# A change to a kernel

A Trainium2 kernel in Tile for eight cores. Each change is traced through the code before it is run; then its result is given, and at the end why.

## The inputs

From the reference program:

~~~python
kernel_name = 'mk_seq_postln_d1_jaxref_r8_d7400a'
~~~

The reference program's inputs, by name, type and shape, before any split over the cores:

~~~text
L0_attn_x: bfloat16 [4, 512, 128]
L0_attn_qkv_w: bfloat16 [384, 128]
L0_attn_qkv_b: bfloat16 [384]
L0_attn_fc_w: bfloat16 [128, 128]
L0_attn_fc_b: bfloat16 [128]
L0_ffn_w1_w: bfloat16 [512, 128]
L0_ffn_w1_s: bfloat16 [512]
L0_ffn_w2_w: bfloat16 [512, 128]
L0_ffn_w2_s: bfloat16 [512]
L0_ffn_h1_w: bfloat16 [512, 512]
L0_ffn_h1_s: bfloat16 [512]
L0_ffn_h2_w: bfloat16 [512, 512]
L0_ffn_h2_s: bfloat16 [512]
L0_ffn_w3_w: bfloat16 [128, 512]
L0_ffn_w3_s: bfloat16 [128]
~~~

## The kernel

This version passes the check below. Lines that stand in the diff are not repeated here, as marked.

~~~python
import math
import concourse.bass as bass
import concourse.tile as tile
from concourse import mybir
from concourse.libnrt import ArmIdentity
from concourse.kernels.custom_comms.operand import get_peer_info
AF = mybir.ActivationFunctionType
OP = mybir.AluOpType
AX = mybir.AxisListType
ENG = mybir.EngineType
F32 = mybir.dt.float32
BF = mybir.dt.bfloat16
SCALE = 8 ** -0.5
EPS = 1e-5
SHIFT = 70.0
ARMS = 128
def input_shard_spec():
    return {"L0_attn_x": (("core_a", "core_b"), None, None)}
def _rank_addr(arm, r):
    want = arm.logical - arm.logical % 8 + r
    for k in range(ARMS):
        a = ArmIdentity(k, n=ARMS)
        if a.logical == want and a.pa.rid == arm.pa.rid:
            return a.pa
    raise ValueError(want)
def kernel(tc, ins, outs):
    nc = tc.nc
# ... lines 28 to 370 stand in the diff
~~~

## The check

Each version is built for the chip and then run in the instruction-level simulator with its race detector on. The run must end, and the outputs must be finite and agree with the reference within bounds. A version can fail by a data race, a semaphore race, a deadlock, NaN or inf, wrong values, a read of memory that it has not written, or a refusal by the build. The simulator fills memory that was never written with NaN and refuses most reads of bytes that still belong to an earlier tile. Tile gives a tile its slot at its first write; tiles of one tag take their slots in the order in which the code first writes them, while other ready work may be reordered; a deadlock over slots is found when the kernel is built.

## Change 1, to the kernel above

~~~diff
--- before.py
+++ after.py
@@ -28,343 +28,416 @@
     out = outs[0]
     with tc.sbuf_pool(name="cst", bufs=1) as cst, tc.sbuf_pool(name="wrk", bufs=2) as wrk, \
             tc.psum_pool(name="ps", bufs=2) as ps, tc.sbuf_pool(name="pp", bufs=3) as pp:
-        every = cst.tile([128, 8, 2, 128], BF, name="every")
-        mine = [cst.tile([128, 128], BF, name=f"mine{t}") for t in range(2)]
-        nc.vector.memset(every[:], 0.0)
-        with tc.collective(replica_groups=[list(range(8))], shared_outs=[every[:]], sems=2) as cc:
-            with tc.manual_schedule(engines={ENG.PE, ENG.Activation}):
-                _body(tc, nc, ins, cst, wrk, ps, pp, every, mine, cc)
-        outv = out[:, :, :].flatten_outer_dims() if hasattr(out, "flatten_outer_dims") else None
+        order = {ENG.PE, ENG.Activation, ENG.DVE, ENG.Pool, ENG.SP}
+        k = _Kernel(tc, nc, ins, cst, wrk, ps, pp)
+        with tc.manual_schedule(engines=order):
+            k.start()
+        with tc.collective(replica_groups=[list(range(8))], shared_outs=[k.every[:]], sems=2) as cc:
+            k.cc = cc
+            with tc.manual_schedule(engines=order):
+                k.main()
         o2 = out[:, :, :].rearrange("b (r p t) e -> p (b r) t e", r=2, p=128)
-        nc.sync.dma_start(out=o2, in_=every[:])
-def _body(tc, nc, ins, cst, wrk, ps, pp, every, mine, cc):
-    x = ins["L0_attn_x"]
-    def ld(eng, shape, name, src):
-        t = cst.tile(shape, BF, name=name)
+        nc.sync.dma_start(out=o2, in_=k.every[:])
+class _Kernel:
+    def __init__(self, tc, nc, ins, cst, wrk, ps, pp):
+        self.tc, self.nc, self.ins, self.cst, self.wrk, self.ps, self.pp = tc, nc, ins, cst, wrk, ps, pp
+    def c(self, shape, name, dt=BF):
+        return self.cst.tile(shape, dt, name=name)
+    def ld(self, eng, shape, name, src):
+        t = self.c(shape, name)
         eng.dma_start(out=t[:], in_=src)
         return t
-    xk = ld(nc.sync, [128, 2, 2, 128], "xk", x[0, :, :].rearrange("(h p t) d -> p h t d", h=2, p=128))
-    wn = ld(nc.scalar, [128, 3, 128], "wn", ins["L0_attn_qkv_w"][:, :].rearrange("(c p) d -> p c d", p=128))
-    brow0 = ld(nc.sync, [1, 384], "brow0", ins["L0_attn_qkv_b"].rearrange("(o e) -> o e", o=1))
-    vb = cst.tile([128, 1], BF, name="vb")
-    nc.sync.dma_start(out=vb[:], in_=ins["L0_attn_qkv_b"].rearrange("(h s j) -> h j s", s=3, j=8)[:, :, 2])
-    fcw = ld(nc.sync, [128, 128], "fcw", ins["L0_attn_fc_w"][:, :])
-    col = lambda n: ins[n].rearrange("(p o) -> p o", p=128)
-    fcb = ld(nc.sync, [128, 1], "fcb", col("L0_attn_fc_b"))
-    wv4 = lambda n: ins[n][:, :].rearrange("(p c) d -> p c d", c=4)
-    w1n = ld(nc.sync, [128, 4, 128], "w1n", wv4("L0_ffn_w1_w"))
-    s1 = ld(nc.sync, [128, 4], "s1", col("L0_ffn_w1_s"))
-    w2n = ld(nc.sync, [128, 4, 128], "w2n", wv4("L0_ffn_w2_w"))
-    s2 = ld(nc.sync, [128, 4], "s2", col("L0_ffn_w2_s"))
-    h1n = ld(nc.sync, [128, 4, 512], "h1n", wv4("L0_ffn_h1_w"))
-    sh1 = ld(nc.sync, [128, 4], "sh1", col("L0_ffn_h1_s"))
-    h2n = ld(nc.sync, [128, 4, 512], "h2n", wv4("L0_ffn_h2_w"))
-    sh2 = ld(nc.sync, [128, 4], "sh2", col("L0_ffn_h2_s"))
-    w3n = ld(nc.sync, [128, 512], "w3n", ins["L0_ffn_w3_w"][:, :])
-    s3 = ld(nc.sync, [128, 1], "s3", col("L0_ffn_w3_s"))
-    nc.scalar.preload_act_table_set("natural_log_exp_and_others")
-    g = nc.gpsimd
-    ident = cst.tile([128, 128], BF, name="ident")
-    g.memset(ident[:], 0.0)
-    g.affine_select(out=ident[:], in_=ident[:], compare_op=OP.not_equal, fill=1.0, base=0,
-                    pattern=[[-1, 128]], channel_multiplier=1)
-    hm = cst.tile([128, 4, 2], F32, name="hm")
-    g.memset(hm[:], 1.0)
-    g.affine_select(out=hm[:], in_=hm[:], compare_op=OP.is_ge, fill=0.0, base=0,
-                    pattern=[[-32, 4], [-8, 2]], channel_multiplier=1)
-    g.affine_select(out=hm[:], in_=hm[:], compare_op=OP.is_ge, fill=0.0, base=7,
-                    pattern=[[32, 4], [8, 2]], channel_multiplier=-1)
-    spr = cst.tile([128, 4, 2], F32, name="spr")
-    g.memset(spr[:], 0.0)
-    g.affine_select(out=spr[:], in_=spr[:], compare_op=OP.not_equal, fill=1.0, base=-16,
-                    pattern=[[-32, 4], [-1, 2]], channel_multiplier=1)
-    wTp = cst.tile([128, 2, 8, 32], BF, name="wTp")
-    g.memset(wTp[:], 0.0)
-    bpad = cst.tile([1, 2, 8, 32], BF, name="bpad")
-    g.memset(bpad[:], 0.0)
-    g.memset(bpad[:, 1, :, 16:18], -1.0)
-    one1 = cst.tile([1, 512], BF, name="one1")
-    g.memset(one1[:], 1.0)
-    selN = cst.tile([128, 4, 32], BF, name="selN")
-    g.memset(selN[:], 0.0)
-    g.tensor_copy(selN[:, :, 16:18], hm[:])
-    tiny = cst.tile([128, 1], F32, name="tiny")
-    g.memset(tiny[:], 1e-30)
-    for i in range(2):
-        g.tensor_copy(bpad[:, i, :, 0:16].rearrange("o h (a j) -> o h a j", a=2),
-                      brow0[:].rearrange("o (h a s j) -> o s h a j", a=2, s=3, j=8)[:, i])
-    vaug = cst.tile([128, 4, 16, 9], BF, name="vaug")
-    g.memset(vaug[:, :, :, 8:9], 1.0)
-    eps = cst.tile([128, 1], F32, name="eps")
-    g.memset(eps[:], EPS)
-    nhalf = cst.tile([128, 1], F32, name="nhalf")
-    g.memset(nhalf[:], -0.5)
-    onesd = cst.tile([128, 128], BF, name="onesd")
-    g.memset(onesd[:], 1.0 / 128)
-    cen = cst.tile([128, 128], BF, name="cen")
-    g.tensor_scalar(cen[:], ident[:], 1.0 / 128, None, op0=OP.subtract)
-    cen2 = cst.tile([128, 128], BF, name="cen2")
-    g.tensor_scalar(cen2[:], cen[:], 2.0, None, op0=OP.mult)
-    msk = cst.tile([128, 2], F32, name="msk")
-    nc.vector.tensor_reduce(out=msk[:], in_=hm[:].rearrange("p g j -> p j g"), axis=AX.X, op=OP.add)
-    nc.vector.tensor_scalar(msk[:], msk[:], SCALE, None, op0=OP.mult)
-    m1 = cst.tile([128, 2], F32, name="m1")
-    nc.vector.tensor_reduce(out=m1[:], in_=spr[:].rearrange("p g j -> p j g"), axis=AX.X, op=OP.add)
-    off = cst.tile([128, 2], F32, name="off")
-    nc.vector.tensor_scalar(off[:], m1[:], -SHIFT, None, op0=OP.mult)
-    rb = cst.tile([128, 1], F32, name="rb")
-    nc.vector.tensor_scalar(rb[:], m1[:, 0:1], m1[:, 1:2], 1.0, op0=OP.add, op1=OP.subtract)
-    nc.vector.tensor_scalar(rb[:], rb[:], 200.0, math.log(SCALE), op0=OP.mult, op1=OP.add)
-    hb = nc.tensor.partition_id() % 2
-    xp = ps.tile([128, 512], BF, name="xp", tag="m")
-    for i in range(4):
-        nc.tensor.transpose(xp[:, i * 128:(i + 1) * 128], xk[:, i // 2, i % 2, :], ident[:])
-    xT = cst.tile([128, 512], BF, name="xT")
-    nc.vector.tensor_copy(xT[:], xp[:])
-    wp = ps.tile([128, 384], BF, name="wp", tag="m")
-    for i in range(3):
-        nc.tensor.transpose(wp[:, i * 128:(i + 1) * 128], wn[:, i, :], ident[:])
-    wpv = wp[:].rearrange("d (h a s j) -> d s h a j", a=2, s=3, j=8)
-    nc.vector.tensor_copy(wTp[:, 1, :, 0:16].rearrange("d h (a j) -> d h a j", a=2), wpv[:, 1])
-    nc.scalar.copy(wTp[:, 0, :, 0:16].rearrange("d h (a j) -> d h a j", a=2), wpv[:, 0])
-    wTv = cst.tile([128, 128], BF, name="wTv")
-    nc.scalar.copy(wTv[:].rearrange("d (h j) -> d h j", j=8), wp[:].rearrange("d (h s j) -> d s h j", s=3, j=8)[:, 2])
-    kT = [cst.tile([128, 512], BF, name=f"kT{i}") for i in range(2)]
-    qm0 = cst.tile([128, 2, 2, 2, 128], BF, name="qm0")
-    qm = [cst.tile([128, 2, 2, 128], BF, name=f"qmf{i}") for i in range(2)]
-    kq = [ps.tile([128, 2, 512], F32, name=f"kq{i}", tag="s") for i in range(2)]
-    for i in range(2):
-        nc.tensor.matmul(kq[i][:, 0], lhsT=bpad[:, 1, 4 * i:4 * i + 4].rearrange("o g r -> o (g r)"), rhs=one1[:], start=True, stop=False)
-        nc.tensor.matmul(kq[i][:, 1, 0:256], lhsT=bpad[:, 0, 4 * i:4 * i + 4].rearrange("o g r -> o (g r)"), rhs=one1[:, 0:256], start=True, stop=False)
-    for i in range(2):
-        nc.tensor.matmul(kq[i][:, 0], lhsT=wTp[:, 1, 4 * i:4 * i + 4].rearrange("d g r -> d (g r)"), rhs=xT[:], start=False, stop=True)
-        nc.tensor.matmul(kq[i][:, 1, 0:256], lhsT=wTp[:, 0, 4 * i:4 * i + 4].rearrange("d g r -> d (g r)"),
-                         rhs=xT[:, bass.ds(hb * 256, 256)], start=False, stop=True)
-        ksq = wrk.tile([128, 512], BF, name=f"ksq{i}", tag="ksq")
-        nc.scalar.activation(ksq[:], kq[i][:, 0], AF.Square)
-        qsq = wrk.tile([128, 256], BF, name=f"qsq{i}", tag="qsq")
-        nc.scalar.activation(qsq[:], kq[i][:, 1, 0:256], AF.Square)
-        kn = ps.tile([128, 512], F32, name=f"kn{i}", tag="m")
-        nc.tensor.matmul(kn[:], lhsT=selN[:].rearrange("p g r -> p (g r)"), rhs=ksq[:], start=True, stop=True)
-        qn = ps.tile([128, 256], F32, name=f"qn{i}", tag="m")
-        nc.tensor.matmul(qn[:], lhsT=selN[:].rearrange("p g r -> p (g r)"), rhs=qsq[:], start=True, stop=True)
-        nc.vector.tensor_copy(kT[i][:], kq[i][:, 0])
-        k2 = wrk.tile([128, 1], F32, name=f"k2{i}", tag="k2")
-        nc.vector.tensor_reduce(out=k2[:], in_=kn[:], axis=AX.X, op=OP.max)
-        for j in range(2):
-            nc.vector.tensor_scalar(qm0[:, i, :, j], kq[i][:, 1, 0:256].rearrange("p (t q) -> p t q", t=2),
-                                    msk[:, j:j + 1], off[:, j:j + 1], op0=OP.mult, op1=OP.add)
-        lq = wrk.tile([128, 256], F32, name=f"lq{i}", tag="lq")
-        nc.scalar.activation(lq[:], qn[:], AF.Ln, bias=tiny[:], scale=k2[:])
-        ct = wrk.tile([128, 2, 128], BF, name=f"ct{i}", tag="ct")
-        nc.scalar.activation(ct[:].rearrange("p t q -> p (t q)"), lq[:], AF.Exp, bias=rb[:], scale=0.5)
-        for j in range(2):
-            nc.vector.scalar_tensor_tensor(out=qm[i][:, :, j], in0=ct[:], scalar=m1[:, j:j + 1], in1=qm0[:, i, :, j],
-                                           op0=OP.mult, op1=OP.add)
-        if i == 0:
-            vp = ps.tile([128, 4, 16, 8], F32, name="vp", tag="y", bufs=1)
-            for kt in range(4):
-                nc.tensor.matmul(vp[:, kt], lhsT=xT[:, kt * 128:(kt + 1) * 128], rhs=wTv[:], start=True, stop=True)
-            nc.vector.tensor_copy(vaug[:, :, :, 0:8], vp[:])
+    def start(self):
+        nc, ins, g, v = self.nc, self.ins, self.nc.gpsimd, self.nc.vector
+        self.hb = nc.tensor.partition_id() % 2
+        x = ins["L0_attn_x"]
+        self.xk = self.ld(nc.sync, [128, 2, 2, 128], "xk", x[0, :, :].rearrange("(h p t) d -> p h t d", h=2, p=128))
+        self.wn = self.ld(nc.scalar, [128, 3, 128], "wn", ins["L0_attn_qkv_w"][:, :].rearrange("(c p) d -> p c d", p=128))
+        nc.scalar.preload_act_table_set("natural_log_exp_and_others")
+        col = lambda n: ins[n].rearrange("(p o) -> p o", p=128)
+        wv4 = lambda n: ins[n][:, :].rearrange("(p c) d -> p c d", c=4)
+        self.brow0 = self.ld(nc.sync, [1, 384], "brow0", ins["L0_attn_qkv_b"].rearrange("(o e) -> o e", o=1))
+        self.vb = self.c([128, 1], "vb")
+        nc.sync.dma_start(out=self.vb[:], in_=ins["L0_attn_qkv_b"].rearrange("(h s j) -> h j s", s=3, j=8)[:, :, 2])
+        self.fcw = self.ld(nc.sync, [128, 128], "fcw", ins["L0_attn_fc_w"][:, :])
+        self.fcb = self.ld(nc.sync, [128, 1], "fcb", col("L0_attn_fc_b"))
+        self.wsrc, self.ssrc = {}, {}
+        for n, full in (("1", "w1"), ("2", "w2"), ("h1", "h1"), ("h2", "h2")):
+            wide = 512 if n[0] == "h" else 128
+            self.ssrc[n] = self.ld(nc.sync, [128, 4], "s" + n, col(f"L0_ffn_{full}_s"))
+            self.wsrc[n] = self.ld(nc.sync, [128, 4, wide], "n" + n, wv4(f"L0_ffn_{full}_w"))
+        self.ssrc["3"] = self.ld(nc.sync, [128, 1], "s3", col("L0_ffn_w3_s"))
+        self.wsrc["3"] = self.ld(nc.sync, [128, 512], "n3", ins["L0_ffn_w3_w"][:, :])
+        self.zz = self.c([128, 512], "zz")
+        v.memset(self.zz[:], 0.0)
+        self.wTp = self.c([128, 2, 8, 32], "wTp")
+        v.memset(self.wTp[:], 0.0)
+        self.bpad = self.c([1, 2, 8, 32], "bpad")
+        v.memset(self.bpad[:], 0.0)
+        v.memset(self.bpad[:, 1, :, 16:18], -1.0)
+        self.one1 = self.c([1, 128], "one1")
+        v.memset(self.one1[:], 1.0)
+        self.every = self.c([128, 8, 2, 128], "every")
+        v.memset(self.every[:], 0.0)
+        self.mine = [self.c([128, 128], f"mine{t}") for t in range(2)]
+        self.ident = ident = self.c([128, 128], "ident")
+        g.memset(ident[:], 0.0)
+        hm = self.c([128, 4, 2], "hm", F32)
+        g.memset(hm[:], 1.0)
+        spr = self.c([128, 4, 2], "spr", F32)
+        g.memset(spr[:], 0.0)
+        self.selN = self.c([128, 4, 32], "selN")
+        g.memset(self.selN[:], 0.0)
+        g.affine_select(out=ident[:], in_=ident[:], compare_op=OP.not_equal, fill=1.0, base=0,
+                        pattern=[[-1, 128]], channel_multiplier=1)
+        g.affine_select(out=hm[:], in_=hm[:], compare_op=OP.is_ge, fill=0.0, base=0,
+                        pattern=[[-32, 4], [-8, 2]], channel_multiplier=1)
+        g.affine_select(out=hm[:], in_=hm[:], compare_op=OP.is_ge, fill=0.0, base=7,
+                        pattern=[[32, 4], [8, 2]], channel_multiplier=-1)
+        g.affine_select(out=spr[:], in_=spr[:], compare_op=OP.not_equal, fill=1.0, base=-16,
+                        pattern=[[-32, 4], [-1, 2]], channel_multiplier=1)
+        g.tensor_copy(self.selN[:, :, 16:18], hm[:])
+        self.tiny = self.c([128, 1], "tiny", F32)
+        g.memset(self.tiny[:], 1e-30)
+        self.eps = self.c([128, 1], "eps", F32)
+        g.memset(self.eps[:], EPS)
+        self.nhalf = self.c([128, 1], "nhalf", F32)
+        g.memset(self.nhalf[:], -0.5)
+        self.vaug = self.c([128, 4, 16, 9], "vaug")
+        g.memset(self.vaug[:, :, :, 8:9], 1.0)
+        self.onesd = self.c([128, 128], "onesd")
+        g.memset(self.onesd[:], 1.0 / 128)
+        self.msk = self.c([128, 2], "msk", F32)
+        v.tensor_reduce(out=self.msk[:], in_=hm[:].rearrange("p g j -> p j g"), axis=AX.X, op=OP.add)
+        v.tensor_scalar(self.msk[:], self.msk[:], SCALE, None, op0=OP.mult)
+        self.m1 = m1 = self.c([128, 2], "m1", F32)
+        v.tensor_reduce(out=m1[:], in_=spr[:].rearrange("p g j -> p j g"), axis=AX.X, op=OP.add)
+        self.rb = rb = self.c([128, 1], "rb", F32)
+        v.tensor_scalar(rb[:], m1[:, 0:1], m1[:, 1:2], 1.0, op0=OP.add, op1=OP.subtract)
+        v.tensor_scalar(rb[:], rb[:], 200.0, math.log(SCALE), op0=OP.mult, op1=OP.add)
+        self.off = self.c([128, 2], "off", F32)
+        v.tensor_scalar(self.off[:], m1[:], -SHIFT, None, op0=OP.mult)
+    def dummy(self, out, n=512):
+        self.nc.tensor.matmul(out, lhsT=self.zz[:, 0:128], rhs=self.zz[:, 0:n], start=True, stop=True)
+    def main(self):
+        nc, ps, wrk, v, a, pe = self.nc, self.ps, self.wrk, self.nc.vector, self.nc.scalar, self.nc.tensor
+        ident, wTp, vaug = self.ident, self.wTp, self.vaug
+        dm = ps.tile([128, 512], F32, name="dm", tag="y", bufs=1)
+        for _ in range(5):
+            self.dummy(dm[:])
+        xp = ps.tile([128, 512], BF, name="xp", tag="m")
+        for i in range(4):
+            pe.transpose(xp[:, i * 128:(i + 1) * 128], self.xk[:, i // 2, i % 2, :], ident[:])
+        self.xT = xT = self.c([128, 512], "xT")
+        v.tensor_copy(xT[:], xp[:])
+        wp = ps.tile([128, 384], BF, name="wp", tag="m")
+        for i in range(3):
+            pe.transpose(wp[:, i * 128:(i + 1) * 128], self.wn[:, i, :], ident[:])
+        wpv = wp[:].rearrange("d (h a s j) -> d s h a j", a=2, s=3, j=8)
+        v.tensor_copy(wTp[:, 1, :, 0:16].rearrange("d h (a j) -> d h a j", a=2), wpv[:, 1])
+        a.copy(wTp[:, 0, :, 0:16].rearrange("d h (a j) -> d h a j", a=2), wpv[:, 0])
+        for i in range(2):
+            v.tensor_copy(self.bpad[:, i, :, 0:16].rearrange("o h (a j) -> o h a j", a=2),
+                          self.brow0[:].rearrange("o (h a s j) -> o s h a j", a=2, s=3, j=8)[:, i])
+        bc = ps.tile([128, 2, 2], F32, name="bc", tag="o", bufs=1)
+        for i in range(2):
+            for s in range(2):
+                pe.matmul(bc[:, i, s:s + 1], lhsT=self.bpad[:, i, 4 * s:4 * s + 4].rearrange("o g r -> o (g r)"),
+                          rhs=self.one1[:, 0:1], start=True, stop=True)
+        bcol = self.c([128, 2, 2], "bcol", F32)
+        v.tensor_copy(bcol[:], bc[:])
+        offs = self.c([128, 2, 2], "offs", F32)
+        for s in range(2):
+            v.scalar_tensor_tensor(out=offs[:, s], in0=self.msk[:], scalar=bcol[:, 0, s:s + 1], in1=self.off[:],
+                                   op0=OP.mult, op1=OP.add)
+        wTv = self.c([128, 128], "wTv")
+        a.copy(wTv[:].rearrange("d (h j) -> d h j", j=8), wp[:].rearrange("d (h s j) -> d s h j", s=3, j=8)[:, 2])
+        kT = self.kT = [self.c([128, 512], f"kT{i}") for i in range(2)]
+        qm0 = [[self.c([128, 2, 128], f"qz{i}{t}") for t in range(2)] for i in range(2)]
+        qm = self.qm = [[self.c([128, 2, 128], f"qm{i}{t}") for t in range(2)] for i in range(2)]
+        selN = self.selN[:].rearrange("p g r -> p (g r)")
+        kq = [ps.tile([128, 2, 512], F32, name=f"kq{i}", tag="s") for i in range(2)]
+        def proj(i):
+            pe.matmul(kq[i][:, 0], lhsT=wTp[:, 1, 4 * i:4 * i + 4].rearrange("d g r -> d (g r)"), rhs=xT[:], start=True, stop=True)
+            pe.matmul(kq[i][:, 1, 0:256], lhsT=wTp[:, 0, 4 * i:4 * i + 4].rearrange("d g r -> d (g r)"),
+                      rhs=xT[:, bass.ds(self.hb * 256, 256)], start=True, stop=True)
+        def qz(i, t):
+            for j in range(2):
+                v.tensor_scalar(qm0[i][t][:, j], kq[i][:, 1, t * 128:(t + 1) * 128],
+                                self.msk[:, j:j + 1], offs[:, i, j:j + 1], op0=OP.mult, op1=OP.add)
+        def qfin(i, t, ct):
+            for j in range(2):
+                v.scalar_tensor_tensor(out=qm[i][t][:, j], in0=ct, scalar=self.m1[:, j:j + 1], in1=qm0[i][t][:, j],
+                                       op0=OP.mult, op1=OP.add)
+        qsq = [self.c([128, 256], f"qsq{i}") for i in range(2)]
+        ksq = [self.c([128, 512], f"ksq{i}") for i in range(2)]
+        k2 = [self.c([128, 1], f"k2{i}", F32) for i in range(2)]
+        proj(0)
+        a.activation(ksq[0][:], kq[0][:, 0], AF.Square, bias=bcol[:, 1, 0:1])
+        a.activation(qsq[0][:], kq[0][:, 1, 0:256], AF.Square, bias=bcol[:, 0, 0:1])
+        proj(1)
+        qz(0, 0)
+        v.tensor_scalar(kT[0][:], kq[0][:, 0], bcol[:, 1, 0:1], None, op0=OP.add)
+        kn = ps.tile([128, 512], F32, name="kn0", tag="m")
+        pe.matmul(kn[:], lhsT=selN, rhs=ksq[0][:], start=True, stop=True)
+        qn0 = ps.tile([128, 256], F32, name="qn0", tag="m")
+        pe.matmul(qn0[:], lhsT=selN, rhs=qsq[0][:], start=True, stop=True)
+        v.tensor_reduce(out=k2[0][:], in_=kn[:], axis=AX.X, op=OP.max)
+        vp = ps.tile([128, 4, 16, 8], F32, name="vp", tag="y", bufs=1)
+        for kt in range(4):
+            pe.matmul(vp[:, kt], lhsT=xT[:, kt * 128:(kt + 1) * 128], rhs=wTv[:], start=True, stop=True)
+        lq = self.c([128, 128], "lq", F32)
+        a.activation(lq[:], qn0[:, 0:128], AF.Ln, bias=self.tiny[:], scale=k2[0][:])
+        ct = self.c([128, 128], "ct")
+        a.activation(ct[:], lq[:], AF.Exp, bias=self.rb[:], scale=0.5)
+        qz(0, 1)
+        qfin(0, 0, ct[:])
+        v.tensor_scalar(kT[1][:], kq[1][:, 0], bcol[:, 1, 1:2], None, op0=OP.add)
+        a.activation(qsq[1][:], kq[1][:, 1, 0:256], AF.Square, bias=bcol[:, 0, 1:2])
+        nc.gpsimd.tensor_tensor(ksq[1][:], kT[1][:], kT[1][:], op=OP.mult)
+        qz(1, 0)
+        self.consts2()
+        self.S(0)
+        qk = self.c([128, 384], "qk", F32)
+        v.tensor_scalar(qk[:, 0:128], qn0[:, 128:256], k2[0][:], 1e-30, op0=OP.mult, op1=OP.add)
+        self.EX(0)
+        qz(1, 1)
+        self.S(1)
+        v.tensor_copy(vaug[:, :, :, 0:8], vp[:])
+        qn1 = ps.tile([128, 256], F32, name="qn1", tag="m")
+        pe.matmul(qn1[:], lhsT=selN, rhs=qsq[1][:], start=True, stop=True)
+        kn = ps.tile([128, 512], F32, name="kn1", tag="m")
+        pe.matmul(kn[:], lhsT=selN, rhs=ksq[1][:], start=True, stop=True)
+        v.tensor_reduce(out=k2[1][:], in_=kn[:], axis=AX.X, op=OP.max)
+        v.tensor_scalar(qk[:, 128:384], qn1[:], k2[1][:], 1e-30, op0=OP.mult, op1=OP.add)
+        def late_guard():
+            a.activation(qk[:], qk[:], AF.Ln)
+            ctr = self.c([128, 384], "ctr")
+            a.activation(ctr[:], qk[:], AF.Exp, bias=self.rb[:], scale=0.5)
+            qfin(1, 0, ctr[:, 128:256])
+            qfin(0, 1, ctr[:, 0:128])
+            qfin(1, 1, ctr[:, 256:384])
+        h = lambda n, c: (lambda: self.hprep(n, c))
+        fill = {
+            0: [self.fcprep], 1: [lambda: self.wprep12("1", 1.0)], 2: [lambda: self.wprep12("2", 0.5)],
+            3: [h("h1", 0)], 4: [h("h1", 1)], 5: [h("h1", 2)], 6: [h("h1", 3)],
+            7: [h("h2", 0)], 8: [h("h2", 1)], 9: [lambda: self.norm(0), h("h2", 2)],
+            10: [lambda: self.fc(0), h("h2", 3)], 11: [lambda: self.ln1a(0), self.w3prep], 12: [lambda: self.ln1b(0)],
+        }
+        for n in range(16):
+            if n:
+                self.EX(n)
+            if n == 1:
+                late_guard()
+            if n + 2 < 16:
+                self.S(n + 2)
+            self.AV(n)
+            if n < 14:
+                self.dummy_o(n)
+            for f in fill.get(n, []):
+                f()
+        self.norm(1)
+        self.l12(0)
+        self.fc(1)
+        self.ln1a(1)
+        self.ln1b(1)
+        a.preload_act_table_set("gelu_and_others")
+        self.l12(1)
+        g0 = self.glu(0)
+        g1 = self.glu(1)
+        p0 = self.hl(0, "h1", g0)
+        r0 = self.gelu(0, "h1", p0)
+        p1 = self.hl(1, "h1", g1)
+        r1 = self.gelu(1, "h1", p1)
+        p0 = self.hl(0, "h2", r0)
+        r0 = self.gelu(0, "h2", p0)
+        p1 = self.hl(1, "h2", r1)
+        f0 = self.fin(0, r0)
+        r1 = self.gelu(1, "h2", p1)
+        self.ln2(0, f0)
+        self.send(0)
+        f1 = self.fin(1, r1)
+        self.ln2(1, f1)
+        self.send(1)
+    def consts2(self):
+        g, s = self.nc.gpsimd, self
+        s.cen = s.c([128, 128], "cen")
+        g.tensor_scalar(s.cen[:], s.ident[:], 1.0 / 128, None, op0=OP.subtract)
+        s.cen2 = s.c([128, 128], "cen2")
+        g.tensor_scalar(s.cen2[:], s.cen[:], 2.0, None, op0=OP.mult)
+        s.dg, s.wt = {}, {}
+        def diags(n, cs, extra=1.0, base=None):
+            f = s.c([128, cs], f"sf{n}", F32)
+            g.tensor_copy(f[:], s.ssrc[n][:])
+            for k in range(cs):
+                d = s.dg[n, k] = s.c([128, 128], f"dg{n}{k}")
+                g.tensor_scalar(d[:], (base or s.ident)[:], f[:, k:k + 1], extra, op0=OP.mult, op1=OP.mult)
+        diags("1", 4)
+        diags("2", 4, 0.5)
+        diags("h1", 4)
+        diags("h2", 4)
+        diags("3", 1, 1.0, s.cen)
     chunks = [(t, st, gp, kp) for t in range(2) for st in range(2) for gp in range(2) for kp in range(2)]
-    sp = {}
-    pt = {}
-    o = {}
-    def S(n):
-        t, st, gp, kp = chunks[n]
-        sp[n] = ps.tile([128, 2, 2, 2, 128], F32, name=f"s{n}", tag="s")
+    def S(self, n):
+        t, st, gp, kp = self.chunks[n]
+        if n == 0:
+            self.sp, self.pt, self.o, self.yc, self.x1, self.ab, self.on = {}, {}, {}, {}, {}, {}, {}
+        sp = self.sp[n] = self.ps.tile([128, 2, 2, 2, 128], F32, name=f"s{n}", tag="s")
         for kk in range(2):
             for b in range(2):
                 r = 32 * (2 * gp + b)
                 k0 = (2 * kp + kk) * 128
-                nc.tensor.matmul(sp[n][:, b, kk], lhsT=kT[st][r:r + 32, k0:k0 + 128],
-                                 rhs=qm[st][r:r + 32, t], start=True, stop=True)
-    def EX(n):
-        pt[n] = pp.tile([128, 2, 2, 2, 128], BF, name=f"p{n}", tag="p")
-        nc.scalar.activation(pt[n][:], sp[n][:], AF.Exp)
-    def AV(n):
-        t, st, gp, kp = chunks[n]
-        if t not in o:
-            o[t] = ps.tile([128, 16, 9], F32, name=f"o{t}", tag="o", bufs=1)
+                self.nc.tensor.matmul(sp[:, b, kk], lhsT=self.kT[st][r:r + 32, k0:k0 + 128],
+                                      rhs=self.qm[st][t][r:r + 32], start=True, stop=True)
+    def EX(self, n):
+        self.pt[n] = self.pp.tile([128, 2, 2, 2, 128], BF, name=f"p{n}", tag="p")
+        self.nc.scalar.activation(self.pt[n][:], self.sp[n][:], AF.Exp)
+    def AV(self, n):
+        t, st, gp, kp = self.chunks[n]
+        if t not in self.o:
+            self.o[t] = self.ps.tile([128, 512], F32, name=f"o{t}", tag="o", bufs=1)
+        ov = self.o[t][:, 0:144].rearrange("p (h j) -> p h j", j=9)
         for kk in range(2):
             for b in range(2):
                 for j in range(2):
                     h = 8 * st + 2 * (2 * gp + b) + j
                     kt = 2 * kp + kk
-                    nc.tensor.matmul(o[t][:, h], lhsT=pt[n][:, b, kk, j], rhs=vaug[:, kt, h],
-                                     start=(kt == 0 and h == 0), stop=(kt == 3), skip_group_check=True)
-    def diag(name, s, c, extra=1.0, base=None):
-        d = wrk.tile([128, 128], BF, name=name, tag="diag", bufs=6)
-        nc.gpsimd.tensor_scalar(d[:], (base or ident)[:], s[:, c:c + 1], extra, op0=OP.mult, op1=OP.mult)
-        return d
-    wt = {}
-    def fcprep():
+                    self.nc.tensor.matmul(ov[:, h], lhsT=self.pt[n][:, b, kk, j], rhs=self.vaug[:, kt, h],
+                                          start=(kt == 0 and h == 0), stop=(kt == 3), skip_group_check=True)
+    def dummy_o(self, n):
+        t = self.chunks[n][0]
+        self.nc.tensor.matmul(self.o[t][:, 144:512], lhsT=self.zz[:, 0:128], rhs=self.zz[:, 0:368],
+                              start=False, stop=False, skip_group_check=True)
+    def fcprep(self):
+        nc, ps = self.nc, self.ps
         fp = ps.tile([128, 128], F32, name="fp", tag="m")
-        nc.tensor.matmul(fp[:], lhsT=fcw[:], rhs=cen[:], start=True, stop=True)
-        fcT = cst.tile([128, 128], BF, name="fcT")
+        nc.tensor.matmul(fp[:], lhsT=self.fcw[:], rhs=self.cen[:], start=True, stop=True)
+        fcT = self.wt["fc"] = self.c([128, 128], "fcT")
         nc.vector.tensor_copy(fcT[:], fp[:])
+    def bprep(self):
+        nc, ps = self.nc, self.ps
         bp = ps.tile([1, 128], F32, name="bp", tag="m")
-        nc.tensor.matmul(bp[:], lhsT=vb[:], rhs=fcT[:], start=True, stop=False)
-        nc.tensor.matmul(bp[:], lhsT=fcb[:], rhs=cen[:], start=False, stop=True)
-        brow = cst.tile([1, 128], BF, name="brow")
-        nc.vector.tensor_copy(brow[:], bp[:])
-        wt["fc"], wt["b"] = fcT, brow
-    sf = {}
-    def wprep12(name, src, s, extra):
-        if name not in sf:
-            f = cst.tile([128, 4], F32, name=f"sf{name}")
-            nc.gpsimd.tensor_copy(f[:], s[:])
-            sf[name] = f
-        p = ps.tile([128, 4, 128], F32, name=f"p{name}", tag="m")
+        nc.tensor.matmul(bp[:], lhsT=self.vb[:], rhs=self.wt["fc"][:], start=True, stop=False)
+        nc.tensor.matmul(bp[:], lhsT=self.fcb[:], rhs=self.cen[:], start=False, stop=True)
+        self.brow = self.c([1, 128], "brow")
+        nc.vector.tensor_copy(self.brow[:], bp[:])
+    def wprep12(self, name, extra):
+        nc = self.nc
+        if name == "1":
+            self.bprep()
+        p = self.ps.tile([128, 4, 128], F32, name=f"p{name}", tag="m")
         for c in range(4):
-            d = diag(f"d{name}{c}", sf[name], c, extra)
-            nc.tensor.matmul(p[:, c], lhsT=src[:, c, :], rhs=d[:], start=True, stop=True)
-        w = cst.tile([128, 4, 128], BF, name=f"T{name}")
+            nc.tensor.matmul(p[:, c], lhsT=self.wsrc[name][:, c, :], rhs=self.dg[name, c][:], start=True, stop=True)
+        w = self.wt[name] = self.c([128, 4, 128], f"T{name}")
         nc.vector.tensor_copy(w[:], p[:])
-        wt[name] = w
-    def hprep(name, src, s, c):
-        if name not in sf:
-            f = cst.tile([128, 4], F32, name=f"sf{name}")
-            nc.gpsimd.tensor_copy(f[:], s[:])
-            sf[name] = f
-            wt[name] = cst.tile([128, 4, 4, 128], BF, name=f"T{name}")
-        d = diag(f"d{name}{c}", sf[name], c)
-        p = ps.tile([128, 4, 128], F32, name=f"p{name}{c}", tag="m")
-        sv = src[:, c, :].rearrange("o (i k) -> o k i", k=4)
+    def hprep(self, name, c):
+        nc = self.nc
+        if c == 0:
+            self.wt[name] = self.c([128, 4, 4, 128], f"T{name}")
+        p = self.ps.tile([128, 4, 128], F32, name=f"p{name}{c}", tag="m")
+        sv = self.wsrc[name][:, c, :].rearrange("o (i k) -> o k i", k=4)
         for k in range(4):
-            nc.tensor.matmul(p[:, k], lhsT=sv[:, k], rhs=d[:], start=True, stop=True)
-        nc.vector.tensor_copy(wt[name][:, :, c, :], p[:])
-    def w3prep():
-        f = cst.tile([128, 1], F32, name="sf3")
-        nc.gpsimd.tensor_copy(f[:], s3[:])
-        d = diag("d3", f, 0, base=cen)
-        p = ps.tile([128, 4, 128], F32, name="p3", tag="m")
-        sv = w3n[:].rearrange("o (i k) -> o k i", k=4)
+            nc.tensor.matmul(p[:, k], lhsT=sv[:, k], rhs=self.dg[name, c][:], start=True, stop=True)
+        nc.vector.tensor_copy(self.wt[name][:, :, c, :], p[:])
+    def w3prep(self):
+        nc = self.nc
+        p = self.ps.tile([128, 4, 128], F32, name="p3", tag="m")
+        sv = self.wsrc["3"][:].rearrange("o (i k) -> o k i", k=4)
         for k in range(4):
-            nc.tensor.matmul(p[:, k], lhsT=sv[:, k], rhs=d[:], start=True, stop=True)
-        w = cst.tile([128, 4, 128], BF, name="T3")
+            nc.tensor.matmul(p[:, k], lhsT=sv[:, k], rhs=self.dg["3", 0][:], start=True, stop=True)
+        w = self.wt["3"] = self.c([128, 4, 128], "T3")
         nc.vector.tensor_copy(w[:], p[:])
-        wt["3"] = w
-    oT, yc, x1, R, ab, gg1, hh = {}, {}, {}, {}, {}, {}, {}
-    def norm(t):
+    def norm(self, t):
+        nc, wrk, ps = self.nc, self.wrk, self.ps
+        ov = self.o[t][:, 0:144].rearrange("p (h j) -> p h j", j=9)
         rc = wrk.tile([128, 16, 1], F32, name=f"rc{t}", tag="rc")
-        nc.vector.reciprocal(rc[:], o[t][:, :, 8:9])
+        nc.vector.reciprocal(rc[:], ov[:, :, 8:9])
         on = wrk.tile([128, 16, 8], BF, name=f"on{t}", tag="on")
-        nc.vector.tensor_tensor(on[:], o[t][:, :, 0:8], rc[:].to_broadcast([128, 16, 8]), op=OP.mult)
-        yc[t] = ps.tile([128, 128], F32, name=f"yc{t}", tag="y", bufs=1)
-        nc.tensor.matmul(yc[t][:], lhsT=cen2[:], rhs=xT[:, bass.ds(hb * 256 + t * 128, 128)], start=True, stop=False)
-        nc.tensor.matmul(yc[t][:], lhsT=wt["b"][:], rhs=one1[:, 0:128], start=False, stop=False)
+        nc.vector.tensor_tensor(on[:], ov[:, :, 0:8], rc[:].to_broadcast([128, 16, 8]), op=OP.mult)
+        yc = self.yc[t] = ps.tile([128, 128], F32, name=f"yc{t}", tag="y", bufs=1)
+        nc.tensor.matmul(yc[:], lhsT=self.cen2[:], rhs=self.xT[:, bass.ds(self.hb * 256 + t * 128, 128)], start=True, stop=False)
+        nc.tensor.matmul(yc[:], lhsT=self.brow[:], rhs=self.one1[:], start=False, stop=False)
+        self.on[t] = on
+    def fc(self, t):
+        nc, wrk, ps = self.nc, self.wrk, self.ps
         tp = ps.tile([128, 128], BF, name=f"tp{t}", tag="m")
-        nc.tensor.transpose(tp[:], on[:].rearrange("p h j -> p (h j)"), ident[:])
-        oT[t] = wrk.tile([128, 128], BF, name=f"oT{t}", tag="oT")
-        nc.vector.tensor_copy(oT[t][:], tp[:])
-        nc.tensor.matmul(yc[t][:], lhsT=wt["fc"][:], rhs=oT[t][:], start=False, stop=True)
-    def ln1(t):
+        nc.tensor.transpose(tp[:], self.on[t][:].rearrange("p h j -> p (h j)"), self.ident[:])
+        oT = wrk.tile([128, 128], BF, name=f"oT{t}", tag="oT")
+        nc.vector.tensor_copy(oT[:], tp[:])
+        nc.tensor.matmul(self.yc[t][:], lhsT=self.wt["fc"][:], rhs=oT[:], start=False, stop=True)
+    def ln1a(self, t):
+        nc, wrk, ps = self.nc, self.wrk, self.ps
         sq = wrk.tile([128, 128], BF, name=f"sq{t}", tag="sq")
-        nc.scalar.activation(sq[:], yc[t][:], AF.Square)
-        vp_ = ps.tile([128, 128], F32, name=f"var{t}", tag="m")
-        nc.tensor.matmul(vp_[:], lhsT=onesd[:], rhs=sq[:], start=True, stop=True)
+        nc.scalar.activation(sq[:], self.yc[t][:], AF.Square)
+        self.var = ps.tile([128, 128], F32, name=f"var{t}", tag="m")
+        nc.tensor.matmul(self.var[:], lhsT=self.onesd[:], rhs=sq[:], start=True, stop=True)
+    def ln1b(self, t):
+        nc, wrk = self.nc, self.wrk
         lv = wrk.tile([128, 128], F32, name=f"lv{t}", tag="lv")
-        nc.scalar.activation(lv[:], vp_[:], AF.Ln, bias=eps[:])
-        R_ = wrk.tile([128, 128], F32, name=f"R{t}", tag="R")
-        nc.scalar.activation(R_[:], lv[:], AF.Exp, scale=-0.5)
-        x1[t] = wrk.tile([128, 128], BF, name=f"x1{t}", tag="x1")
-        nc.vector.tensor_tensor(x1[t][:], yc[t][:], R_[:], op=OP.mult)
-    def l12(t):
-        abt = ps.tile([128, 2, 4, 128], F32, name=f"ab{t}", tag="s")
-        a, b = abt[:, 0], abt[:, 1]
-        for c in range(4):
-            nc.tensor.matmul(a[:, c], lhsT=wt["1"][:, c], rhs=x1[t][:], start=True, stop=True)
-        for c in range(4):
-            nc.tensor.matmul(b[:, c], lhsT=wt["2"][:, c], rhs=x1[t][:], start=True, stop=True)
-        ab[t] = (a, b)
-    def glu_act(t):
+        nc.scalar.activation(lv[:], self.var[:], AF.Ln, bias=self.eps[:])
+        R = wrk.tile([128, 128], F32, name=f"R{t}", tag="R")
+        nc.scalar.activation(R[:], lv[:], AF.Exp, scale=-0.5)
+        self.x1[t] = wrk.tile([128, 128], BF, name=f"x1{t}", tag="x1")
+        nc.vector.tensor_tensor(self.x1[t][:], self.yc[t][:], R[:], op=OP.mult)
+    def l12(self, t):
+        ab = self.ab[t] = self.ps.tile([128, 2, 4, 128], F32, name=f"ab{t}", tag="s")
+        for hf in range(2):
+            for i in range(2):
+                for c in (2 * hf, 2 * hf + 1):
+                    self.nc.tensor.matmul(ab[:, i, c], lhsT=self.wt["12"[i]][:, c], rhs=self.x1[t][:],
+                                          start=True, stop=True)
+    def glu(self, t):
+        nc, wrk, ab = self.nc, self.wrk, self.ab[t]
         th = wrk.tile([128, 4, 128], F32, name=f"th{t}", tag="th")
-        nc.scalar.activation(th[:], ab[t][0], AF.Tanh, scale=0.5)
         u = wrk.tile([128, 4, 128], F32, name=f"u{t}", tag="u")
-        nc.vector.scalar_tensor_tensor(out=u[:], in0=th[:], scalar=1.0, in1=ab[t][0], op0=OP.add, op1=OP.mult)
         gt = wrk.tile([128, 4, 128], BF, name=f"g{t}", tag="g")
-        nc.vector.tensor_tensor(gt[:], u[:], ab[t][1], op=OP.mult)
-        gg1[t] = gt
-    def hl(t, name, src):
-        p = ps.tile([128, 4, 128], F32, name=f"h{name}{t}", tag="m")
-        for c in range(4):
-            for k in range(4):
-                nc.tensor.matmul(p[:, c], lhsT=wt[name][:, k, c], rhs=src[:, k], start=(k == 0), stop=(k == 3))
+        for s in (slice(0, 2), slice(2, 4)):
+            nc.scalar.activation(th[:, s], ab[:, 0, s], AF.Tanh, scale=0.5)
+            nc.vector.scalar_tensor_tensor(out=u[:, s], in0=th[:, s], scalar=1.0, in1=ab[:, 0, s], op0=OP.add, op1=OP.mult)
+            nc.vector.tensor_tensor(gt[:, s], u[:, s], ab[:, 1, s], op=OP.mult)
+        return gt
+    def hl(self, t, name, src):
+        p = self.ps.tile([128, 4, 128], F32, name=f"h{name}{t}", tag="m")
+        first = True
+        for ks, cs in (((0, 1), (0, 1, 2, 3)), ((2, 3), (0, 1)), ((2, 3), (2, 3))):
+            for k in ks:
+                for c in cs:
+                    self.nc.tensor.matmul(p[:, c], lhsT=self.wt[name][:, k, c], rhs=src[:, k], start=first,
+                                          stop=(k == 3), skip_group_check=True)
+                    first = False
         return p
-    def gelu(t, name, p):
-        r = wrk.tile([128, 4, 128], BF, name=f"r{name}{t}", tag="r" + name)
-        nc.scalar.activation(r[:], p[:], AF.Gelu)
+    def gelu(self, t, name, p):
+        r = self.wrk.tile([128, 4, 128], BF, name=f"r{name}{t}", tag="r" + name)
+        for s in (slice(0, 2), slice(2, 4)):
+            self.nc.scalar.activation(r[:, s], p[:, s], AF.Gelu)
         return r
-    def fin(t, src):
-        f = ps.tile([128, 129], F32, name=f"f{t}", tag="m")
+    def fin(self, t, src):
+        nc = self.nc
+        f = self.ps.tile([128, 129], F32, name=f"f{t}", tag="o" if t else "y", bufs=1)
         nc.vector.memset(f[:, 128:129], (128 * EPS) ** 0.5)
-        nc.tensor.matmul(f[:, 0:128], lhsT=x1[t][:], rhs=cen[:], start=True, stop=False)
+        nc.tensor.matmul(f[:, 0:128], lhsT=self.x1[t][:], rhs=self.cen[:], start=True, stop=False)
         for k in range(4):
-            nc.tensor.matmul(f[:, 0:128], lhsT=src[:, k], rhs=wt["3"][:, k], start=False, stop=(k == 3))
+            nc.tensor.matmul(f[:, 0:128], lhsT=src[:, k], rhs=self.wt["3"][:, k], start=False, stop=(k == 3))
         return f
-    def ln2(t, f):
+    def ln2(self, t, f):
+        nc, wrk = self.nc, self.wrk
         j2 = wrk.tile([128, 129], BF, name=f"j2{t}", tag="j2")
         ss = wrk.tile([128, 1], F32, name=f"ss{t}", tag="ss")
         nc.scalar.activation(j2[:], f[:], AF.Square, scale=128 ** -0.5, accum_out=ss[:])
         rs = wrk.tile([128, 1], F32, name=f"rs{t}", tag="rs")
-        nc.gpsimd.tensor_tensor(rs[:], ss[:], nhalf[:], op=OP.pow)
-        nc.vector.tensor_scalar(mine[t][:], f[:, 0:128], rs[:], None, op0=OP.mult)
-        nc.vector.tensor_copy(every[:, 0, t, :], mine[t][:])
-    def send(t):
+        nc.gpsimd.tensor_tensor(rs[:], ss[:], self.nhalf[:], op=OP.pow)
+        nc.vector.tensor_scalar(self.mine[t][:], f[:, 0:128], rs[:], None, op0=OP.mult)
+        nc.vector.tensor_copy(self.every[:, 0, t, :], self.mine[t][:])
+    def send(self, t):
+        tc, cc, every = self.tc, self.cc, self.every
         for arm in tc.SwitchCoreId([ENG.Pool], n=ARMS):
             r = arm.logical % 8
             if r != 0:
                 pi = get_peer_info(arm.pa, _rank_addr(arm, 0))
-                cc.remote_dma(every[:, r, t, :], mine[t][:], remote_sem=cc.sems[t], pid=pi.peer_pid,
+                cc.remote_dma(every[:, r, t, :], self.mine[t][:], remote_sem=cc.sems[t], pid=pi.peer_pid,
                               routing_id=pi.peer_routing_id, dma_engine_mask=pi.peer_dma_mask)
             elif t == 1:
                 tot = sum(bin(get_peer_info(_rank_addr(arm, k), arm.pa).peer_dma_mask).count("1") for k in range(1, 8))
                 cc.wait_entry_barrier(synchronizes=[every[:]])
                 for u in range(2):
                     cc.wait_inc(cc.sems[u], tot, acquire=[every[:, :, u, :]])
-    fill = {
-        0: [lambda: fcprep()],
-        1: [lambda: wprep12("1", w1n, s1, 1.0)],
-        2: [lambda: wprep12("2", w2n, s2, 0.5)],
-        3: [lambda: hprep("h1", h1n, sh1, 0)],
-        4: [lambda: hprep("h1", h1n, sh1, 1)],
-        5: [lambda: hprep("h1", h1n, sh1, 2)],
-        6: [lambda: hprep("h1", h1n, sh1, 3)],
-        7: [lambda: hprep("h2", h2n, sh2, 0)],
-        8: [lambda: hprep("h2", h2n, sh2, 1)],
-        9: [lambda: norm(0)],
-        10: [lambda: hprep("h2", h2n, sh2, 2)],
-        11: [lambda: ln1(0)],
-        12: [lambda: hprep("h2", h2n, sh2, 3)],
-        13: [lambda: w3prep()],
-    }
-    S(0)
-    S(1)
-    for n in range(16):
-        EX(n)
-        if n + 2 < 16:
-            S(n + 2)
-        AV(n)
-        for f in fill.get(n, []):
-            f()
-    norm(1)
-    l12(0)
-    ln1(1)
-    glu_act(0)
-    p = hl(0, "h1", gg1[0])
-    r1_0 = gelu(0, "h1", p)
-    l12(1)
-    glu_act(1)
-    p = hl(0, "h2", r1_0)
-    r2_0 = gelu(0, "h2", p)
-    p = hl(1, "h1", gg1[1])
-    r1_1 = gelu(1, "h1", p)
-    f = fin(0, r2_0)
-    ln2(0, f)
-    send(0)
-    p = hl(1, "h2", r1_1)
-    r2_1 = gelu(1, "h2", p)
-    f = fin(1, r2_1)
-    ln2(1, f)
-    send(1)
~~~

### Trace

1. The diff, in order.
   - `kernel`: `order` now holds PE, Activation, DVE, Pool and SP. Before, only PE and Activation were manual. `start()` runs before the collective, `main()` inside it.
   - `start`: loads, constants and memsets; `zz`, `bpad`, `one1` [1,128], `every`, `msk`, `m1`, `rb`, `off`.
   - `main`: `dm` in tag "y"; `bc` in tag "o"; biases move from PSUM matmuls to `bcol`/`offs`; `qm` is split per t; `late_guard`; a new `fill` table.
   - `consts2`: diagonal matrices `dg` are kept in `cst`.
   - `S`, `EX`, `AV`: `o{t}` widens to [128,512] F32; `dummy_o` writes columns 144:512.
   - Preps, `norm`, `fc`, `ln1a`, `ln1b`, `l12`, `glu`, `hl`, `gelu`, `fin` (tags "y"/"o"), `ln2`, `send`.

2. PSUM total. Tag "s": `kq`, `s{n}` and `ab` are 4096 bytes, 2 banks, times 2 bufs, 4 banks. Tag "m": 1 bank times 2. Tags "y" and "o": 1 bank each with `bufs=1`. The sum is 8 banks. `o{t}` at 2048 bytes fills exactly its bank. It fits.

3. Bias algebra. `bpad[:, 0]` is q and `bpad[:, 1]` is k. `bc[:, i, s]` gives 128 rows for half s, with rows 16:18 of each k group equal to -1. `kT[i]` becomes product plus `bcol[:, 1, i]`, so these rows are 0 + (-1) = -1, as the bias matmul gave. `offs[:, s]` = msk·bias + off, and `qz` adds it to kq·msk, which equals (kq + bias)·msk + off. This closes.

4. Writers before readers. `self.wt["12"[i]]` indexes the string and yields keys "1" and "2", both set by `wprep12`. `wt["b"]` is replaced by `self.brow`, written in `bprep` under `wprep12("1")` at n=1, before `norm(0)`. `dg` is filled in `consts2` before `fcprep` and the `wprep12` calls. `self.cen` is also made there. `qm[1][0]` is written by `late_guard` at n=1 and first read by S(4), issued at n=2. `qm[0][1]` is first read by S(8), issued at n=6. All close.

5. Do the dummy matmuls spoil the sums? For n=0, `start=(kt == 0 and h == 0)` is true for h=0, kt=0 and clears the bank's bits, as the Trainium skill's PSUM page states for `first_mm`. `dummy_o(0)` has `start=False` and touches only columns 144:512, first overwriting with zero and later adding zero. Columns 0:144 keep their bits. Values hold. `hl` likewise sets start once per bank, with disjoint columns for c, so each c overwrites at k=0 and adds later.

6. Early slot turns. Tag "s": kq0, kq1, s0, s1. S(0) needs the readers of kq0: two squares, `qz(0,0)`, the `kT[0]` copy and `qz(0,1)`, all ahead of it. S(1) needs `qz(1,1)`, which stands before it and needs kq1, `msk` and `offs`. Tag "m": xp, wp, kn0, qn0, qn1, kn1. kn1 takes the slot of qn0, whose last reader `qk[:, 0:128]` stands ahead of it. Tag "y": dm then vp, both written on PE. Tag "o": bc is read by `bcol`, then o0 is written at AV(0). No cycle here.

7. Tag "o" at the change of t. `chunks` has t outermost with 2·2·2 = 8 entries per t. Chunk 0 is (0,0,0,0), chunk 7 is (0,1,1,1), chunk 8 is (1,0,0,0). `AV(8)` therefore finds `t not in self.o`, makes `o1` with `tag="o", bufs=1`, and its first matmul is `o1`'s first write. The one slot still belongs to o0 until every access of o0 is done. Which accesses are last? `norm(0)` reads it: `nc.vector.reciprocal(rc[:], ov[:, :, 8:9])` and `nc.vector.tensor_tensor(on[:], ov[:, :, 0:8], ...)`. Its place is `9: [lambda: self.norm(0), h("h2", 2)]`, one trip after AV(8).

8. Can DVE reach those two reads while PE stands at AV(8)? Their data come from AV(0) to AV(7), all complete by then. In the old code DVE was not in the manual set, so the ready reads could be ordered before other DVE work, and PE's AV(8) could then proceed. The new `order` contains `ENG.DVE`, so DVE keeps code order.
   - PE around there: AV(7), dummy_o(7), hprep("h2",0) matmuls, S(10), AV(8), dummy_o(8), hprep("h2",1) matmuls, S(11), AV(9), dummy_o(9), norm(0) matmuls.
   - DVE around there: copy of hprep("h2",0), copy of hprep("h2",1), then the reciprocal and multiply of norm(0).

9. Follow the waits. PE at AV(8) waits for o0's release, that is, for DVE's reciprocal and multiply. On DVE these stand behind `nc.vector.tensor_copy(self.wt[name][:, :, c, :], p[:])` of hprep("h2",1), called by `8: [h("h2", 1)]`. That copy reads `ph21`, written by four PE matmuls that stand behind AV(8). So AV(8) → norm(0) reads → copy at trip 8 → matmuls at trip 8 → AV(8). PE is manual too, so the matmuls cannot pass AV(8). The cycle depends on no timing.

10. Does a second slot or another release break it? The `bufs=1` in `AV` overrides the pool's 2, and bc, o0, o1 and f1 share the tag. `ph21` needs its own write, and the "m" slots do not help since its matmuls cannot issue. Nothing closes the cycle.

11. The rest, briefly. At the tail, f0 takes tag "y" after yc1, whose last reader, the `x1` multiply in `ln1b(1)`, stands earlier. f1 takes "o" after norm(1). `send` keeps its per-t semaphores and its acquire, and `every` is still memset before the collective. No earlier fault appears.

12. Weighing. The bias rewrite, the shared-bank dummies and the split tiles hold. The slot cycle of tag "o" between PE and the newly ordered DVE at trip 8 is certain on every schedule and would be met when the kernel is built. The forecast is a deadlock.

Verdict before the run: it deadlocks (chance of passing: 4 in 100).

### Result

The version deadlocked.

~~~text
concourse.bass_interp.DeadlockException: Deadlock detected!
Tile o1_551 (needed by I-552, InstMatmult from kernel.py::305) is waiting for a slot of tag 'o' of pool 'ps' (bufs=1); all of that tag's slots are held by o0_358.
If the tiles on a line above must be live at the same time, raise bufs= for their tag or give some of them another tag.
Core 0, ins I-553, InstMatmult from kernel.py::305 deadlocked waiting for instruction I-552, InstMatmult from kernel.py::305 to start in instruction I-553
Core 0, ins I-554, InstMatmult from kernel.py::305 deadlocked waiting for instruction I-552, InstMatmult from kernel.py::305 to start in instruction I-554
Core 0, ins I-556, InstMatmult from kernel.py::305 deadlocked waiting for instruction I-552, InstMatmult from kernels/tile_own_d
~~~

## Trying a fix

Steps 7 to 9 found it. The message's o1_551, needed by I-552, is AV(8)'s first write, and o0_358 holds the only tag 'o' slot until norm(0) reads it. Those DVE reads must precede DVE work fed by PE behind AV(8). The message is cut at its end.

~~~diff
--- before.py
+++ after.py
@@ -222,5 +222,5 @@
             0: [self.fcprep], 1: [lambda: self.wprep12("1", 1.0)], 2: [lambda: self.wprep12("2", 0.5)],
             3: [h("h1", 0)], 4: [h("h1", 1)], 5: [h("h1", 2)], 6: [h("h1", 3)],
-            7: [h("h2", 0)], 8: [h("h2", 1)], 9: [lambda: self.norm(0), h("h2", 2)],
+            7: [lambda: self.norm(0), h("h2", 0)], 8: [h("h2", 1)], 9: [h("h2", 2)],
             10: [lambda: self.fc(0), h("h2", 3)], 11: [lambda: self.ln1a(0), self.w3prep], 12: [lambda: self.ln1b(0)],
         }
~~~

At trip 7 norm(0) stands behind AV(7) and dummy_o(7), and its reads need nothing from AV(8), so o0 is released. Its yc0 takes tag 'y' from vp, read before trip 0; brow and cen2 exist already. No PSUM is added. The later turns of 'y', 'o', 'm' and 's' have their readers ahead. A race or a value fault in the ordered Pool sends or the tail, hidden by the deadlock, remains the main risk. Chance of passing: 82 in 100.

The patched version passed the check.

The pass confirms that `norm(0)` at trip 7 ends the deadlock and that ordering five engines hides no second fault from the check; it does not settle values or races on a chip, where the patched version was not run. The patch cures the fault, and DVE stays in `order`. It gives up the later place of `norm(0)`, so `yc0` holds tag "y" two trips longer. Behind `h("h2", 0)` in the same list it would also stand ahead of `AV(8)`.

## Why change 1 failed

The rule comes from the stated check, a slot is given at first write, together with the code's manual order: on each manual engine, the last reads of the old tile must not stand behind work that needs the new tile's first write. The old kernel also had `norm(0)` at trip 9 and `bufs=1`, but only PE and Activation were manual, so the DVE reads could go ahead of the copy of trip 8.

On a chip. The build stops while the instructions are being ordered, so no program exists and nothing reaches a chip.

The trace in hindsight. The forecast of a deadlock was right, and steps 7 to 9 decided it. Recounted: `chunks` has 8 entries per t, so 8 is the first with t=1; PSUM comes to 4 + 2 + 1 + 1 = 8 banks. The result settles the slot cycle of tag "o". The later pass of the patched version, which leaves `dummy_o`, the bias rewrite and the `hl` order alone, agrees with steps 3, 5 and 11 in the simulator. Step 8's account of the old schedule rests on DVE being left out of the manual set, which the diff prints.

To carry over. When a change puts another engine under manual order, check each tag that takes more tiles than it has slots, those with `bufs=1` first: the last uses of the tile that gives up the slot must not stand, on their own engine, behind anything that needs the new tile's first write or work queued behind it.
